# A change to a kernel

A Trainium2 kernel in Tile for eight cores. Each change is traced through the code before it is run; then its result is given, and at the end why.

## The inputs

From the reference program:

~~~python
kernel_name = 'mk_adj_ffn_d1_adj_r2_41131b'
~~~

The reference program's inputs, by name, type and shape, before any split over the cores:

~~~text
x: bfloat16 [1354, 256]
adj: bfloat16 [1354, 1354]
L0_gnn_W_sa: bfloat16 [256, 256]
L0_gnn_a_sa: bfloat16 [1, 512]
L0_gnn_W_gcnb: bfloat16 [256, 256]
L0_gnn_b_gcnb: bfloat16 [256]
L0_gnn_Wa: bfloat16 [1, 512]
L0_gnn_ba: bfloat16 [1]
L0_gnn_Wb: bfloat16 [1, 512]
L0_gnn_bb: bfloat16 [1]
L0_ffn_gate_w: bfloat16 [256, 16]
L0_ffn_routing_bias: bfloat16 [16]
L0_ffn_w1: bfloat16 [16, 256, 1365]
L0_ffn_w2: bfloat16 [16, 256, 1365]
L0_ffn_w3: bfloat16 [16, 1365, 256]
L0_ffn_sw1: bfloat16 [256, 1365]
L0_ffn_sw2: bfloat16 [256, 1365]
L0_ffn_sw3: bfloat16 [1365, 256]
~~~

## The kernel

This version passes the check below. Parts that the changes do not touch are left out, as marked.

~~~python
import concourse.bass as bass
from concourse import mybir
from concourse.masks import make_identity
BF = mybir.dt.bfloat16
F32 = mybir.dt.float32
ALU = mybir.AluOpType
ACT = mybir.ActivationFunctionType
AX = mybir.AxisListType
N, D, H, E = 1354, 256, 1365, 16
NT, LAST = 11, 74
OWN, HALF = 170, 85
HT = [128] * 10 + [85]
S, HS, NP, BIG, DUM = 216, 108, 5, 16384.0, 1360
TAB = DUM + S
FL = 340
PL = 256 + 16 + 4
U32, I32 = mybir.dt.uint32, mybir.dt.int32
ET = mybir.EngineType
def input_shard_spec():
    return {}
def kernel(tc, ins, outs):
    nc = tc.nc
    out = outs[0]
    x, adj = ins["x"], ins["adj"]
    with tc.sbuf_pool(name="const", bufs=1) as cp, \
         tc.sbuf_pool(name="work", bufs=2) as wp, \
         tc.sbuf_pool(name="wts", bufs=1) as wt:
        xa = cp.tile([128, NT, D], BF, name="xa")
# ... lines 29 to 33 left out
        xo = cp.tile([HALF, 2, D], BF, name="xo")
        nc.scalar.dma_start(out=xo[:], in_=x[bass.ds(start, OWN), :].rearrange("(h p) d -> p h d", p=HALF))
        ao = cp.tile([HALF, 2, N], BF, name="ao")
        nc.scalar.dma_start(out=ao[:], in_=adj[bass.ds(start, OWN), :].rearrange("(h p) d -> p h d", p=HALF))
        wsa = cp.tile([128, 2, D], BF, name="wsa")
        nc.scalar.dma_start(out=wsa[:], in_=ins["L0_gnn_W_sa"].rearrange("(k p) d -> p k d", p=128))
        prow = cp.tile([12, 128], BF, name="prow")
        for i, nm in enumerate(("L0_gnn_a_sa", "L0_gnn_Wa", "L0_gnn_Wb")):
            nc.sync.dma_start(out=prow[4 * i:4 * i + 4, :], in_=ins[nm].rearrange("o (k p) -> (o k) p", p=128))
        wgc = cp.tile([128, 2, D], BF, name="wgc")
        nc.sync.dma_start(out=wgc[:], in_=ins["L0_gnn_W_gcnb"].rearrange("(k p) d -> p k d", p=128))
        bgc = cp.tile([HALF, D], BF, name="bgc")
        nc.sync.dma_start(out=bgc[:], in_=ins["L0_gnn_b_gcnb"].rearrange("(o d) -> o d", o=1).to_broadcast([HALF, D]))
        bab = cp.tile([HALF, 2], BF, name="bab")
        nc.sync.dma_start(out=bab[:, 0:1], in_=ins["L0_gnn_ba"].rearrange("(o d) -> o d", o=1).to_broadcast([HALF, 1]))
        nc.sync.dma_start(out=bab[:, 1:2], in_=ins["L0_gnn_bb"].rearrange("(o d) -> o d", o=1).to_broadcast([HALF, 1]))
        gw = cp.tile([128, 2, E], BF, name="gw")
        nc.sync.dma_start(out=gw[:], in_=ins["L0_ffn_gate_w"].rearrange("(k p) e -> p k e", p=128))
        rb = cp.tile([HALF, E], BF, name="rb")
        nc.sync.dma_start(out=rb[:], in_=ins["L0_ffn_routing_bias"].rearrange("(o d) -> o d", o=1).to_broadcast([HALF, E]))
        ident = cp.tile([128, 128], BF, name="ident")
        make_identity(nc, ident[:])
        ident32 = cp.tile([128, 128], F32, name="ident32")
        nc.vector.tensor_copy(out=ident32[:], in_=ident[:])
        mhalf = cp.tile([128, 13], F32, name="mhalf")
        nc.vector.memset(mhalf[:], -0.5)
        ones = cp.tile([128, 128], BF, name="ones")
        nc.vector.memset(ones[:], 1.0)
        st = cp.tile([128, 13, 6], F32, name="st")
        nc.vector.memset(st[:], 1.0)
        W = []
        for j in range(3):
            W.append((wt.tile([128, 2, H], BF, name=f"w1_{j}"), wt.tile([128, 2, H], BF, name=f"w2_{j}"), wt.tile([128, 11, D], BF, name=f"w3_{j}")))
        W += W[0:3]
        def load_expert(j, e, behind=None):
# ... lines 69 to 77 left out
            if behind is not None:
                for d, b in zip(ds[:3], [behind] + ds):
                    tc.add_manual_dep(d.ins, b.ins.name, mybir.DependencyInfo(mybir.DependencyClass.Sync, mybir.DependencyReason.DATA), reason="rows first")
# ... lines 81 to 83 left out
        ohs = cp.tile([128, NP, E], F32, name="ohs")
        offs = cp.tile([128, NP], F32, name="offs")
        gio = cp.tile([128, 8, 3], F32, name="gio")
        nc.gpsimd.iota(gio[:], pattern=[[1, 8], [8, 3]], base=0, channel_multiplier=0, allow_small_or_imprecise_dtypes=True)
        g3 = cp.tile([128, 3], F32, name="g3")
        nc.vector.tensor_copy(out=g3[:], in_=gio[:, bass.ds(pid, 1), :].rearrange("p o j -> p (o j)"))
        eio = cp.tile([128, E], F32, name="eio")
        nc.gpsimd.iota(eio[:], pattern=[[1, E]], base=0, channel_multiplier=0, allow_small_or_imprecise_dtypes=True)
        eoh = cp.tile([128, 2, E], F32, name="eoh")
        nc.gpsimd.iota(eoh[:], pattern=[[-1, 2], [1, E]], base=0, channel_multiplier=0, allow_small_or_imprecise_dtypes=True)
        c2 = cp.tile([128, 1], F32, name="c2")
# ... lines 95 to 97 left out
        iof = cp.tile([128, S], F32, name="iof")
        nc.gpsimd.iota(iof[:], pattern=[[1, S]], base=0, channel_multiplier=0, allow_small_or_imprecise_dtypes=True)
        iob = cp.tile([128, S], BF, name="iob")
        nc.vector.tensor_copy(out=iob[:], in_=iof[:])
        one16 = cp.tile([128, E], F32, name="one16")
        nc.vector.memset(one16[:], 1.0)
        ndum = cp.tile([HS, 2], F32, name="ndum")
        nc.gpsimd.iota(ndum[:], pattern=[[-HS, 2]], base=-DUM, channel_multiplier=-1, allow_small_or_imprecise_dtypes=True)
        onesm = cp.tile([HALF, 128], BF, name="onesm")
        nc.vector.memset(onesm[:], 1.0)
        um = cp.tile([HALF, 128], BF, name="um")
        nc.vector.memset(um[:], 1.0)
        nc.gpsimd.affine_select(out=um[:], in_=um[:], pattern=[[1, 128]], compare_op=ALU.is_gt, fill=0.0, base=0, channel_multiplier=-1)
        valid = cp.tile([HALF, 16], BF, name="valid")
# ... lines 112 to 114 left out
        mine = cp.tile([HALF, 2, PL], BF, name="mine")
        auf = cp.tile([HALF, 2, 2], F32, name="auf")
# ... lines 117 to 121 left out
        M = cp.tile([HALF, 17, E], BF, name="M")
        nc.vector.memset(M[:, 16, :], 0.0)
        tab = nc.dram_tensor("tab", [TAB, PL], BF)
        acc = nc.dram_tensor("acc", [TAB, D], BF)
        zero = cp.tile([HALF, 4, PL], BF, name="zero")
# ... lines 127 to 130 left out
        nc.sync.dma_start(out=tab[DUM:TAB, :].rearrange("(p k) d -> p k d", k=3), in_=zero[:72, 0:3, :])
        gp = tc.psum_pool(name="gp", bufs=1)
        with gp as gp:
            rows = [128] * 10 + [LAST]
            rr = cp.tile([128, 13], F32, name="rr")
            nbs = cp.tile([128, 13], F32, name="nbs")
            def norm_consts(st, rr, nbs, lo, hi, p=128):
                n = hi - lo
                dd = wp.tile([128, 13], F32, tag="ln_d")
                sm = wp.tile([128, 13], F32, tag="ln_s")
                vv = wp.tile([128, 13], F32, tag="ln_v")
                nc.vector.tensor_tensor(out=dd[:p, :n], in0=st[:p, lo:hi, 1], in1=st[:p, lo:hi, 4], op=ALU.subtract)
                nc.vector.tensor_tensor(out=vv[:p, :n], in0=st[:p, lo:hi, 2], in1=st[:p, lo:hi, 5], op=ALU.add)
                nc.vector.scalar_tensor_tensor(out=dd[:p, :n], in0=dd[:p, :n], scalar=64.0, in1=dd[:p, :n], op0=ALU.mult, op1=ALU.mult)
                nc.vector.tensor_tensor(out=vv[:p, :n], in0=vv[:p, :n], in1=dd[:p, :n], op=ALU.add)
                nc.vector.tensor_scalar(out=vv[:p, :n], in0=vv[:p, :n], scalar1=1.0 / D, scalar2=1e-5, op0=ALU.mult, op1=ALU.add)
                nc.gpsimd.tensor_tensor(out=rr[:p, lo:hi], in0=vv[:p, :n], in1=mhalf[:p, :n], op=ALU.pow)
                nc.vector.tensor_tensor(out=sm[:p, :n], in0=st[:p, lo:hi, 1], in1=st[:p, lo:hi, 4], op=ALU.add)
                nc.vector.scalar_tensor_tensor(out=nbs[:p, lo:hi], in0=sm[:p, :n], scalar=-0.5, in1=rr[:p, lo:hi], op0=ALU.mult, op1=ALU.mult)
            def normalize(eng, out, src, k, r, rr=rr, nbs=nbs):
                if eng is nc.scalar:
                    nc.scalar.activation(out=out, in_=src, func=ACT.Identity, scale=rr[:r, k:k + 1], bias=nbs[:r, k:k + 1])
                else:
                    eng.tensor_scalar(out=out, in0=src, scalar1=rr[:r, k:k + 1], scalar2=nbs[:r, k:k + 1], op0=ALU.mult, op1=ALU.add)
            xn = cp.tile([128, NT, D], BF, name="xn")
            xno = cp.tile([HALF, 2, D], BF, name="xno")
            for k in range(3):
                nc.vector.bn_stats(out=st[:, 2 + k, :], in_=xa[:, k, :])
            for h in range(2):
                nc.vector.bn_stats(out=st[:HALF, h, :], in_=xo[:, h, :])
            for k in range(3, 6):
                nc.vector.bn_stats(out=st[:, 2 + k, :], in_=xa[:, k, :])
            norm_consts(st, rr, nbs, 0, 8)
            for k in range(6, NT):
                nc.vector.bn_stats(out=st[:rows[k], 2 + k, :], in_=xa[:rows[k], k, :])
            for h in range(2):
                normalize(nc.vector, xno[:, h, :], xo[:, h, :], h, HALF)
            norm_consts(st, rr, nbs, 8, 13)
            pv = gp.tile([128, 512], F32, name="pv")
            nc.vector.memset(pv[:, 0:32], 0.0)
            pvb = gp.tile([128, 12], BF, tag="tr", bufs=3)
            nc.tensor.transpose(pvb[:], prow[:], ident[:12, :12])
            cols = cp.tile([128, 3, 2, 2], BF, name="cols")
            nc.vector.tensor_copy(out=cols[:].rearrange("p a b c -> p (a b c)"), in_=pvb[:])
            pw = gp.tile([128, 2, D], BF, tag="tr", bufs=3)
# ... lines 176 to 178 left out
            wT = cp.tile([128, 2, D], BF, name="wT")
            nc.scalar.copy(out=wT[:], in_=pw[:])
            for k in range(2):
                for q in range(2):
                    nc.tensor.matmul(pv[:, 2 * k:2 * k + 2], lhsT=wT[:, q, k * 128:(k + 1) * 128], rhs=cols[:, 0, :, q], start=(q == 0), stop=(q == 1))
            vb = cp.tile([128, 2, 2], BF, name="vb")
            nc.vector.tensor_copy(out=vb[:].rearrange("p k s -> p (k s)"), in_=pv[:, 0:4])
            vlb = cp.tile([128, 2, 128], BF, name="vlb")
            nc.vector.tensor_copy(out=vlb[:], in_=vb[:, :, 0:1].to_broadcast([128, 2, 128]))
            xT0 = cp.tile([128, 2 * NT, 128], BF, name="xT0")
            for g in range(3):
                pt = gp.tile([128, 8, 128], BF, tag="tr", bufs=3)
                n = 8 if g < 2 else 6
                for i in range(n):
                    k, q = divmod(8 * g + i, 2)
# ... lines 194 to 196 left out
                if g == 2:
                    nc.scalar.copy(out=xT0[:, 20:22, :LAST], in_=pt[:, 4:6, :LAST])
            aT = cp.tile([128, NT, OWN], BF, name="aT")
            for ks in (range(0, 5), range(5, 10), range(10, 11)):
                pt = gp.tile([128, 5, 2, 86], BF, tag="tr", bufs=3)
                n, r = len(ks), rows[ks[0]]
                for k in ks:
                    for h in range(2):
                        nc.tensor.transpose(pt[:r, k - ks[0], h, :HALF], ao[:, h, k * 128:k * 128 + r], ident[:HALF, :HALF])
                ev = nc.vector.tensor_copy if ks[0] == 5 else nc.scalar.copy
                ev(out=aT[:r, ks[0]:ks[0] + n, :].rearrange("p k (h i) -> p k h i", h=2), in_=pt[:r, :n, :, :HALF])
            xoT = cp.tile([128, 2, OWN], BF, name="xoT")
            pt = gp.tile([128, 2, 2, 86], BF, tag="tr", bufs=3)
            for k in range(2):
                for h in range(2):
                    nc.tensor.transpose(pt[:, k, h, :HALF], xno[:, h, k * 128:(k + 1) * 128], ident[:HALF, :HALF])
            nc.vector.tensor_copy(out=xoT[:].rearrange("p k (h i) -> p k h i", h=2), in_=pt[:, :, :, :HALF])
            psl = gp.tile([128, OWN], F32, name="psl")
            for k in range(2):
                nc.tensor.matmul(psl[:], lhsT=vlb[:, k, :], rhs=xoT[:, k, :], start=(k == 0), stop=(k == 1))
            for k in range(2):
                nc.tensor.matmul(pv[:, 4:5], lhsT=ones[:], rhs=vb[:, k, 1:2], start=(k == 0), stop=(k == 1))
            vs = cp.tile([128, 1], F32, name="vs")
            nc.vector.tensor_copy(out=vs[:], in_=pv[:, 4:5])
            sr = cp.tile([128, NT], F32, name="sr")
            psr = pv[:, 16:32]
            for lo, hi in ((0, 6), (6, NT)):
                for k in range(lo, hi):
                    for q in range(2):
                        nc.tensor.matmul(psr[:rows[k], k:k + 1], lhsT=xT0[:, 2 * k + q, :rows[k]], rhs=vb[:, q, 1:2], start=(q == 0), stop=(q == 1))
                nc.vector.tensor_tensor(out=sr[:, lo:hi], in0=psr[:, lo:hi], in1=rr[:, 2 + lo:2 + hi], op=ALU.mult)
                nc.vector.scalar_tensor_tensor(out=sr[:, lo:hi], in0=nbs[:, 2 + lo:2 + hi], scalar=vs[:], in1=sr[:, lo:hi], op0=ALU.mult, op1=ALU.add)
            for k in range(NT):
                normalize(nc.scalar if k in (0, 2, 4) else nc.vector, xn[:rows[k], k, :], xa[:rows[k], k, :], 2 + k, rows[k])
            sc = cp.tile([128, NT, OWN], F32, name="sc")
            ex = cp.tile([128, NT, OWN], BF, name="ex")
            eT = cp.tile([128, NT, OWN], BF, name="eT")
            for lo, hi in ((0, 3), (3, 6), (6, 9), (9, 10), (10, 11)):
                r = rows[lo]
                for k in range(lo, hi):
                    nc.scalar.activation(out=sc[:r, k, :], in_=psl[:r], func=ACT.Identity, bias=sr[:r, k:k + 1])
                nc.vector.scalar_tensor_tensor(out=sc[:r, lo:hi, :], in0=sc[:r, lo:hi, :], scalar=0.01, in1=sc[:r, lo:hi, :], op0=ALU.mult, op1=ALU.max)
                nc.scalar.activation(out=ex[:r, lo:hi, :], in_=sc[:r, lo:hi, :], func=ACT.Exp, scale=-1.0)
                nc.vector.scalar_tensor_tensor(out=eT[:r, lo:hi, :], in0=aT[:r, lo:hi, :], scalar=0.0, in1=ex[:r, lo:hi, :], op0=ALU.not_equal, op1=ALU.mult)
            gT = cp.tile([128, 2, OWN], BF, name="gT")
            hT0 = cp.tile([128, 2, OWN], BF, name="hT0")
            for mat, dst, nm in ((aT, gT, "pag"), (eT, hT0, "peg")):
                pg2 = gp.tile([128, 2, OWN], F32, name=nm)
                for q in range(2):
                    for k in range(NT):
                        nc.tensor.matmul(pg2[:, q, :], lhsT=xn[:rows[k], k, q * 128:(q + 1) * 128], rhs=mat[:rows[k], k, :], start=(k == 0), stop=(k == NT - 1))
                nc.scalar.copy(out=dst[:], in_=pg2[:])
            pm = gp.tile([HALF, 64], F32, name="pm")
            for h in range(2):
                hs = slice(h * HALF, (h + 1) * HALF)
                for k in range(4):
                    nc.tensor.matmul(pm[:, 2 * h:2 * h + 2], lhsT=(gT[:, k, hs] if k < 2 else xoT[:, k - 2, hs]), rhs=cols[:, 1:3].rearrange("p a b c -> p a (b c)")[:, :, k], start=(k == 0), stop=(k == 3))
            for h in range(2):
                for k in range(NT):
                    nc.tensor.matmul(pm[:, 8 + h:9 + h], lhsT=eT[:rows[k], k, h * HALF:(h + 1) * HALF], rhs=ones[:rows[k], 0:1], start=(k == 0), stop=(k == NT - 1))
            pb = gp.tile([HALF, 2, D], F32, tag="tr", bufs=3)
            for h in range(2):
                for k in range(2):
                    nc.tensor.matmul(pb[:, h, :], lhsT=gT[:, k, h * HALF:(h + 1) * HALF], rhs=wgc[:, k, :], start=(k == 0), stop=(k == 1))
            pa = gp.tile([HALF, 2, D], F32, tag="tr", bufs=3)
            for h in range(2):
                for k in range(2):
                    nc.tensor.matmul(pa[:, h, :], lhsT=hT0[:, k, h * HALF:(h + 1) * HALF], rhs=wsa[:, k, :], start=(k == 0), stop=(k == 1))
            g = cp.tile([HALF, 2, 2], F32, name="g")
            nc.vector.tensor_tensor(out=g[:], in0=pm[:, 0:4].rearrange("p (h c) -> p h c", c=2), in1=bab[:].unsqueeze(1).to_broadcast([HALF, 2, 2]), op=ALU.add)
            nc.scalar.activation(out=g[:], in_=g[:], func=ACT.Tanh, scale=0.5)
            nc.vector.tensor_scalar(out=g[:], in0=g[:], scalar1=0.5, scalar2=0.5, op0=ALU.mult, op1=ALU.add)
            den = cp.tile([HALF, 2], F32, name="den")
            nc.vector.tensor_scalar(out=den[:], in0=pm[:, 8:10], scalar1=1e-5, scalar2=None, op0=ALU.add)
            nc.vector.reciprocal(out=den[:], in_=den[:])
            nc.vector.tensor_tensor(out=den[:], in0=den[:], in1=g[:, :, 0], op=ALU.mult)
            x5 = cp.tile([HALF, 2, D], F32, name="x5")
            nc.vector.tensor_scalar(out=x5[:], in0=xo[:], scalar1=0.5, scalar2=None, op0=ALU.add)
            zb = cp.tile([HALF, 2, D], F32, name="zb")
            nc.vector.tensor_tensor(out=zb[:], in0=pb[:], in1=bgc[:].unsqueeze(1).to_broadcast([HALF, 2, D]), op=ALU.add)
            y = cp.tile([HALF, 2, D], F32, name="y")
            xn2 = cp.tile([HALF, 2, D], F32, name="xn2")
            w = cp.tile([HALF, 2, E], F32, name="w")
            st2 = cp.tile([HALF, 2, 6], F32, name="st2")
            rr2 = cp.tile([HALF, 2], F32, name="rr2")
            nbs2 = cp.tile([HALF, 2], F32, name="nbs2")
            for h in range(2):
                nc.scalar.activation(out=zb[:, h, :], in_=zb[:, h, :], func=ACT.Identity, scale=g[:, h, 1:2])
            for h in range(2):
                nc.vector.scalar_tensor_tensor(out=zb[:, h, :], in0=pa[:, h, :], scalar=den[:, h:h + 1], in1=zb[:, h, :], op0=ALU.mult, op1=ALU.add)
                nc.scalar.activation(out=zb[:, h, :], in_=zb[:, h, :], func=ACT.Tanh, scale=0.5)
                nc.vector.scalar_tensor_tensor(out=y[:, h, :], in0=zb[:, h, :], scalar=0.5, in1=x5[:, h, :], op0=ALU.mult, op1=ALU.add)
                nc.vector.bn_stats(out=st2[:, h, :], in_=y[:, h, :])
            norm_consts(st2, rr2, nbs2, 0, 2, HALF)
            normalize(nc.vector, xn2[:, 0, :], y[:, 0, :], 0, HALF, rr2, nbs2)
            normalize(nc.scalar, xn2[:, 1, :], y[:, 1, :], 1, HALF, rr2, nbs2)
            xT = cp.tile([128, 2, OWN], BF, name="xT")
            xT32 = cp.tile([128, 2, OWN], F32, name="xT32")
            pt = gp.tile([128, 2, OWN], F32, tag="tr", bufs=3)
            for h in range(2):
                for k in range(2):
                    nc.tensor.transpose(pt[:, k, h * HALF:(h + 1) * HALF], xn2[:, h, k * 128:(k + 1) * 128], ident32[:HALF, :HALF])
            nc.vector.tensor_copy(out=xT32[:], in_=pt[:])
            nc.scalar.copy(out=xT[:], in_=pt[:])
            gw32 = cp.tile([128, 2, E], F32, name="gw32")
            nc.gpsimd.tensor_copy(out=gw32[:], in_=gw[:])
            for h in range(2):
                for k in range(2):
                    nc.tensor.matmul(pm[:, 16 + E * h:16 + E * (h + 1)], lhsT=xT32[:, k, h * HALF:(h + 1) * HALF], rhs=gw32[:, k, :], start=(k == 0), stop=(k == 1))
            lg = cp.tile([HALF, 2, E], F32, name="lg")
            nc.vector.tensor_tensor(out=lg[:], in0=pm[:, 16:48].rearrange("p (h e) -> p h e", e=E), in1=rb[:].unsqueeze(1).to_broadcast([HALF, 2, E]), op=ALU.add)
            m8 = cp.tile([HALF, 2, 8], F32, name="m8")
            for h in range(2):
                nc.vector.max(out=m8[:, h, :], in_=lg[:, h, :])
            exg = cp.tile([HALF, 2, E], F32, name="exg")
            nc.vector.tensor_tensor(out=exg[:], in0=lg[:], in1=m8[:, :, 0:1].to_broadcast([HALF, 2, E]), op=ALU.subtract)
            last_exp = nc.scalar.activation(out=exg[:], in_=exg[:], func=ACT.Exp)
            nc.vector.tensor_tensor(out=lg[:], in0=lg[:], in1=m8[:, :, 3:4].to_broadcast([HALF, 2, E]), op=ALU.is_ge)
            nc.vector.tensor_tensor(out=exg[:], in0=exg[:], in1=lg[:], op=ALU.mult)
            sm = cp.tile([HALF, 2], F32, name="sm")
            nc.vector.reduce_sum(out=sm[:], in_=exg[:], axis=AX.X)
            nc.vector.reciprocal(out=sm[:], in_=sm[:])
            nc.gpsimd.tensor_copy(out=mine[:, :, 0:D], in_=xn2[:])
            nc.vector.tensor_tensor(out=mine[:, :, D:D + E], in0=exg[:], in1=sm[:].unsqueeze(2).to_broadcast([HALF, 2, E]), op=ALU.mult)
        pp = tc.psum_pool(name="ps", bufs=2)
        man = tc.manual_schedule(engines={ET.PE, ET.DVE, ET.Activation, ET.Pool})
        with pp as pp, man:
            every = cp.tile([HALF, 8, 2, PL], BF, name="every")
# ... lines 325 to 329 left out
            nc.sync.dma_start(out=tab[0:DUM, :].rearrange("(s p) d -> p s d", p=HALF), in_=ev)
            def steps(gen, n=100):
                for _ in range(n):
                    if next(gen, True):
                        break
            def ffn_a(j, xt, n, fill=iter(()), per=0, hooks={}):
                w1, w2, w3 = W[j]
                hT = wp.tile([128, 11, S], BF, tag="hT")
                for t0 in range(0, 11, 2):
                    ts = list(range(t0, min(t0 + 2, 11)))
                    m, nt = HT[t0], len(ts)
                    pa = pp.tile([128, 2, S], F32, tag="a")
                    pb = pp.tile([128, 2, S], F32, tag="b")
# ... lines 343 to 346 left out
                    sg = wp.tile([128, 2, S], F32, tag="sg", bufs=2)
# ... lines 348 to 352 left out
            def ffn_b(j, hT, n, h):
                w3 = W[j][2]
                r = n // 2
                po = pp.tile([128, D], F32, tag="o")
                for t in range(11):
                    m = HT[t]
                    nc.tensor.matmul(po[:r], lhsT=hT[:m, t, h * r:(h + 1) * r], rhs=w3[:m, t, :], start=(t == 0), stop=(t == 10))
                return po
            yb = cp.tile([HALF, 2, D], BF, name="yb")
            hTs = ffn_a(0, xT, OWN)
            nc.vector.scalar_tensor_tensor(out=M[:, 0:16, :], in0=ev[:, :, D:D + E], scalar=0.0, in1=valid[:].unsqueeze(2).to_broadcast([HALF, 16, E]), op0=ALU.is_gt, op1=ALU.mult)
            prk = pp.tile([128, 17, E], F32, tag="tr")
# ... lines 365 to 367 left out
            Z = cp.tile([HALF, 16, E], F32, name="Z")
            nc.vector.scalar_tensor_tensor(out=Z[:], in0=prk[:HALF, 0:16, :], scalar=-BIG, in1=M[:, 0:16, :], op0=ALU.add, op1=ALU.mult)
            tot = cp.tile([128, E], F32, name="tot")
            nc.scalar.copy(out=tot[:], in_=prk[:, 16, :])
            eji = cp.tile([128, 3], I32, name="eji")
            def blocks():
                nb = cp.tile([128, E], F32, name="nb")
# ... lines 375 to 380 left out
                incl = cp.tile([128, E], F32, name="incl")
                nc.vector.tensor_tensor_scan(out=incl[:], data0=one16[:], data1=nb[:], initial=0.0, op0=ALU.mult, op1=ALU.add)
                yield
                excl = cp.tile([128, E], F32, name="excl")
# ... lines 385 to 387 left out
                lo = cp.tile([128, 3, E], F32, name="lo")
# ... lines 389 to 395 left out
                ej = cp.tile([128, 3], F32, name="ej")
# ... lines 397 to 402 left out
                b0 = cp.tile([128, 3], F32, name="b0")
# ... lines 404 to 412 left out
            def pick(j, eng):
                zs = wp.tile([HALF, 16, E], F32, tag="zs")
                eng.tensor_tensor(out=zs[:], in0=Z[:], in1=ohs[:HALF, j:j + 1, :].to_broadcast([HALF, 16, E]), op=ALU.mult)
                return zs
            def rows(j, zs):
                q = wp.tile([HALF, 16], F32, tag="q")
                nc.vector.reduce_sum(out=q[:], in_=zs[:], axis=AX.X)
                yield
                nc.vector.tensor_scalar(out=q[:], in0=q[:], scalar1=offs[:HALF, j:j + 1], scalar2=None, op0=ALU.add)
                pos[j]["q"] = q
                yield
            def index(j, pr, c, fetch):
                rs = wp.tile([HS, 2, c + 3], F32, tag="rs%d" % c)
                nc.vector.tensor_copy(out=rs[:], in_=pr[:])
                rid = wp.tile([HS, 2], F32, tag="rid")
                nc.vector.scalar_tensor_tensor(out=rid[:], in0=rs[:, :, c], scalar=float(HALF), in1=rs[:, :, c + 1], op0=ALU.mult, op1=ALU.add)
                dm = wp.tile([HS, 2], F32, tag="dm")
                nc.vector.scalar_tensor_tensor(out=dm[:], in0=rs[:, :, c + 2], scalar=-1.0, in1=ndum[:], op0=ALU.add, op1=ALU.mult)
                ri = wp.tile([HS, 2], I32, tag="ri", bufs=3)
                nc.vector.tensor_tensor(out=ri[:], in0=rid[:], in1=dm[:], op=ALU.add)
                pos[j].update(ri=ri, rs=rs)
                if fetch:
                    xg = wp.tile([HS, 2, PL], BF, tag="xg", bufs=3)
# ... lines 436 to 438 left out
            def onehot(j, zs, pool):
# ... lines 440 to 443 left out
                hh = wp.tile([HALF, 16, 2], F32, tag="hh")
                nc.vector.tensor_scalar(out=hh[:, :, 1], in0=q[:], scalar1=float(HS), scalar2=None, op0=ALU.is_ge)
                yield
                qi = wp.tile([HALF, 16], F32, tag="qi")
                nc.vector.scalar_tensor_tensor(out=qi[:], in0=hh[:, :, 1], scalar=-float(HS), in1=q[:], op0=ALU.mult, op1=ALU.add)
                A = wp.tile([HALF, 16, HS], BF, tag="A")
# ... lines 450 to 454 left out
                rb = wp.tile([HALF, 16, 2, 3], BF, tag="rb")
# ... lines 456 to 461 left out
            def locate(j):
                A, rb = pos[j]["A"], pos[j]["rb"]
                pr = pp.tile([HS, 2, 3], F32, tag="tr")
                for n, s in enumerate(pos[j]["order"]):
                    nc.tensor.matmul(pr[:].rearrange("p h c -> p (h c)"), lhsT=A[:, s, :], rhs=rb[:, s].rearrange("p h c -> p (h c)"), start=(n == 0), stop=(n == 15))
                index(j, pr, 0, True)
            def weights(j):
                w16 = pos[j]["xg"][:, :, D:D + E] if j else pos[j]["rs"][:, :, 0:E]
                wv = wp.tile([HS, 2, E], F32, tag="wv")
                nc.vector.tensor_tensor(out=wv[:], in0=w16, in1=ohs[:HS, j:j + 1, :].to_broadcast([HS, 2, E]), op=ALU.mult)
                ws = wp.tile([HS, 2], F32, tag="ws", bufs=3)
                nc.vector.reduce_sum(out=ws[:], in_=wv[:], axis=AX.X)
                pos[j].update(ws=ws, ys=wp.tile([HS, 2, D], BF, tag="ys", name="ys"))
            def flip(j):
                xg = pos[j]["xg"]
                xt = wp.tile([128, 2, S], BF, tag="xtg")
                pt = pp.tile([128, 2, S], BF, tag="tr")
                for h in range(2):
                    for k in range(2):
                        nc.tensor.transpose(pt[:, k, h * HS:(h + 1) * HS], xg[:, h, k * 128:(k + 1) * 128], ident[:HS, :HS])
                nc.scalar.copy(out=xt[:], in_=pt[:])
                return xt
            def put(j, h, po):
                ys, ri = pos[j]["ys"], pos[j]["ri"]
                nc.scalar.activation(out=ys[:, h, :], in_=po[:HS], func=ACT.Copy, scale=pos[j]["ws"][:, h:h + 1])
                d = nc.gpsimd.indirect_dma_start(out=acc[:, :], out_offset=bass.IndirectOffsetOnAxis(ap=ri[:, h:h + 1].bitcast(U32), axis=0), in_=ys[:, h, :], in_offset=None, compute_op=ALU.add)
                pos[j]["d%d" % h] = d
                if h:
                    tc.declare_no_dep(d.ins, pos[j]["d0"].ins, reason="disjoint rows")
# ... lines 491 to 495 left out
            P = wp.tile([HALF, 16, S], BF, tag="P", bufs=1)
# ... lines 497 to 499 left out
            px = [pp.tile([128, S], F32, tag="tr", name="px") for _ in range(2)]
# ... lines 501 to 507 left out
            xt = wp.tile([128, 2, S], BF, tag="xtg")
            nc.vector.tensor_copy(out=xt[:, 0, :], in_=px[0][:])
            nc.scalar.copy(out=xt[:, 1, :], in_=px[1][:])
            pos_s.append(ffn_b(0, hTs, OWN, 1))
            def load_dynamic(j):
                e = nc.values_load(eji[0:1, j - 2:j - 1], engines=[ET.SP], min_val=0, max_val=E - 1)
                load_expert(j + 1, e, pos[j - 1]["g"])
            def own():
                for h in range(2):
                    nc.vector.tensor_tensor(out=yb[:, h, :], in0=pos_s[h][:HALF], in1=y[:, h, :], op=ALU.add)
                nc.sync.dma_start(out=acc[bass.ds(pid * OWN, OWN), :].rearrange("(h p) d -> p h d", p=HALF), in_=yb[:])
            def first():
                steps(f1)
                locate(1)
            def zero_rows():
                pr = pp.tile([HS, 2, E + 3], F32, tag="tr")
                for h in range(2):
                    for s in range(16):
                        nc.tensor.matmul(pr[:, h, :], lhsT=P[:, s, h * HS:(h + 1) * HS], rhs=ev[:, s, D:D + E + 3], start=(s == 0), stop=(s == 15))
                index(0, pr, E, False)
# ... lines 528 to 554 left out
            gat = cp.tile([128, 8, FL], BF, name="gat")
            shard = cp.tile([128, FL], BF, name="shard")
# ... lines 557 to 568 left out
~~~

## The check

Each version is built for the chip and then run in the instruction-level simulator with its race detector on. The run must end, and the outputs must be finite and agree with the reference within bounds. A version can fail by a data race, a semaphore race, a deadlock, NaN or inf, wrong values, a read of memory that it has not written, or a refusal by the build. The simulator fills memory that was never written with NaN and refuses most reads of bytes that still belong to an earlier tile. Tile gives a tile its slot at its first write; tiles of one tag take their slots in the order in which the code first writes them, while other ready work may be reordered; a deadlock over slots is found when the kernel is built. The race detector takes semaphore waits and drains, with what follows from them, as order. Queue order serves between TensorE's matmuls and transposes, except in the row-tile case below; on another engine it does not order a compute instruction's write after an earlier compute instruction's read, whatever the distance. It also counts as data races, when nothing orders them, two engines on one PSUM bank and 32-partition quadrant, reads included; two matmuls from different row tiles of one tiling mode into one bank and quadrant; and two Pool instructions in which different Q7 cores both read or both write the same 16 partitions, the cores being counted from each operand's start partition. A wait on an engine's compute instruction covers its earlier compute instructions. Most reads of SBUF or PSUM bytes last written under another tensor's name are refused, padding included.

## Change 1, to the kernel above

~~~diff
--- before.py
+++ after.py
@@ -59,6 +59,8 @@
         nc.vector.memset(mhalf[:], -0.5)
         ones = cp.tile([128, 128], BF, name="ones")
         nc.vector.memset(ones[:], 1.0)
+        wz = cp.tile([128, 512], BF, name="wz")
+        nc.vector.memset(wz[:], 0.0)
         st = cp.tile([128, 13, 6], F32, name="st")
         nc.vector.memset(st[:], 1.0)
         W = []
@@ -130,14 +132,18 @@
         nc.sync.dma_start(out=acc[DUM:TAB, :].rearrange("(p k) d -> p k d", k=3), in_=zero[:72, 0:3, 0:D])
         nc.sync.dma_start(out=tab[DUM:TAB, :].rearrange("(p k) d -> p k d", k=3), in_=zero[:72, 0:3, :])
         gp = tc.psum_pool(name="gp", bufs=1)
-        with gp as gp:
+        man0 = tc.manual_schedule(engines={ET.PE, ET.DVE, ET.Activation, ET.Pool})
+        with gp as gp, man0:
             rows = [128] * 10 + [LAST]
+            idle = gp.tile([128, 512], F32, name="idle")
+            def warm(n):
+                for _ in range(n):
+                    nc.tensor.matmul(idle[:], lhsT=ones[:], rhs=wz[:], start=True, stop=True)
             rr = cp.tile([128, 13], F32, name="rr")
             nbs = cp.tile([128, 13], F32, name="nbs")
-            def norm_consts(st, rr, nbs, lo, hi, p=128):
+            def norm_a(st, rr, lo, hi, p=128):
                 n = hi - lo
                 dd = wp.tile([128, 13], F32, tag="ln_d")
-                sm = wp.tile([128, 13], F32, tag="ln_s")
                 vv = wp.tile([128, 13], F32, tag="ln_v")
                 nc.vector.tensor_tensor(out=dd[:p, :n], in0=st[:p, lo:hi, 1], in1=st[:p, lo:hi, 4], op=ALU.subtract)
                 nc.vector.tensor_tensor(out=vv[:p, :n], in0=st[:p, lo:hi, 2], in1=st[:p, lo:hi, 5], op=ALU.add)
@@ -145,6 +151,9 @@
                 nc.vector.tensor_tensor(out=vv[:p, :n], in0=vv[:p, :n], in1=dd[:p, :n], op=ALU.add)
                 nc.vector.tensor_scalar(out=vv[:p, :n], in0=vv[:p, :n], scalar1=1.0 / D, scalar2=1e-5, op0=ALU.mult, op1=ALU.add)
                 nc.gpsimd.tensor_tensor(out=rr[:p, lo:hi], in0=vv[:p, :n], in1=mhalf[:p, :n], op=ALU.pow)
+            def norm_b(st, rr, nbs, lo, hi, p=128):
+                n = hi - lo
+                sm = wp.tile([128, 13], F32, tag="ln_s")
                 nc.vector.tensor_tensor(out=sm[:p, :n], in0=st[:p, lo:hi, 1], in1=st[:p, lo:hi, 4], op=ALU.add)
                 nc.vector.scalar_tensor_tensor(out=nbs[:p, lo:hi], in0=sm[:p, :n], scalar=-0.5, in1=rr[:p, lo:hi], op0=ALU.mult, op1=ALU.mult)
             def normalize(eng, out, src, k, r, rr=rr, nbs=nbs):
@@ -154,39 +163,29 @@
                     eng.tensor_scalar(out=out, in0=src, scalar1=rr[:r, k:k + 1], scalar2=nbs[:r, k:k + 1], op0=ALU.mult, op1=ALU.add)
             xn = cp.tile([128, NT, D], BF, name="xn")
             xno = cp.tile([HALF, 2, D], BF, name="xno")
+            pv = gp.tile([128, 512], F32, name="pv")
+            nc.vector.memset(pv[:, 0:32], 0.0)
+            psr = pv[:, 16:32]
+            pm = pv[:HALF, 64:128]
+            warm(8)
             for k in range(3):
                 nc.vector.bn_stats(out=st[:, 2 + k, :], in_=xa[:, k, :])
-            for h in range(2):
-                nc.vector.bn_stats(out=st[:HALF, h, :], in_=xo[:, h, :])
-            for k in range(3, 6):
-                nc.vector.bn_stats(out=st[:, 2 + k, :], in_=xa[:, k, :])
-            norm_consts(st, rr, nbs, 0, 8)
-            for k in range(6, NT):
-                nc.vector.bn_stats(out=st[:rows[k], 2 + k, :], in_=xa[:rows[k], k, :])
-            for h in range(2):
-                normalize(nc.vector, xno[:, h, :], xo[:, h, :], h, HALF)
-            norm_consts(st, rr, nbs, 8, 13)
-            pv = gp.tile([128, 512], F32, name="pv")
-            nc.vector.memset(pv[:, 0:32], 0.0)
             pvb = gp.tile([128, 12], BF, tag="tr", bufs=3)
             nc.tensor.transpose(pvb[:], prow[:], ident[:12, :12])
-            cols = cp.tile([128, 3, 2, 2], BF, name="cols")
-            nc.vector.tensor_copy(out=cols[:].rearrange("p a b c -> p (a b c)"), in_=pvb[:])
             pw = gp.tile([128, 2, D], BF, tag="tr", bufs=3)
             for k in range(2):
                 for q in range(2):
                     nc.tensor.transpose(pw[:, q, k * 128:(k + 1) * 128], wsa[:, k, q * 128:(q + 1) * 128], ident[:])
             wT = cp.tile([128, 2, D], BF, name="wT")
             nc.scalar.copy(out=wT[:], in_=pw[:])
-            for k in range(2):
-                for q in range(2):
-                    nc.tensor.matmul(pv[:, 2 * k:2 * k + 2], lhsT=wT[:, q, k * 128:(k + 1) * 128], rhs=cols[:, 0, :, q], start=(q == 0), stop=(q == 1))
-            vb = cp.tile([128, 2, 2], BF, name="vb")
-            nc.vector.tensor_copy(out=vb[:].rearrange("p k s -> p (k s)"), in_=pv[:, 0:4])
-            vlb = cp.tile([128, 2, 128], BF, name="vlb")
-            nc.vector.tensor_copy(out=vlb[:], in_=vb[:, :, 0:1].to_broadcast([128, 2, 128]))
+            cols = cp.tile([128, 3, 2, 2], BF, name="cols")
+            nc.scalar.copy(out=cols[:].rearrange("p a b c -> p (a b c)"), in_=pvb[:])
+            for h in range(2):
+                nc.vector.bn_stats(out=st[:HALF, h, :], in_=xo[:, h, :])
+            for k in range(3, 6):
+                nc.vector.bn_stats(out=st[:, 2 + k, :], in_=xa[:, k, :])
             xT0 = cp.tile([128, 2 * NT, 128], BF, name="xT0")
-            for g in range(3):
+            def flip_x(g):
                 pt = gp.tile([128, 8, 128], BF, tag="tr", bufs=3)
                 n = 8 if g < 2 else 6
                 for i in range(n):
@@ -196,128 +195,193 @@
                 nc.scalar.copy(out=xT0[:, 8 * g:8 * g + nf, :], in_=pt[:, :nf, :])
                 if g == 2:
                     nc.scalar.copy(out=xT0[:, 20:22, :LAST], in_=pt[:, 4:6, :LAST])
+            flip_x(0)
+            norm_a(st, rr, 0, 8)
+            for k in range(2):
+                for q in range(2):
+                    nc.tensor.matmul(pv[:, 2 * k:2 * k + 2], lhsT=wT[:, q, k * 128:(k + 1) * 128], rhs=cols[:, 0, :, q], start=(q == 0), stop=(q == 1))
+            flip_x(1)
+            vb = cp.tile([128, 2, 2], BF, name="vb")
+            nc.vector.tensor_copy(out=vb[:].rearrange("p k s -> p (k s)"), in_=pv[:, 0:4])
+            vlb = cp.tile([128, 2, 128], BF, name="vlb")
+            nc.vector.tensor_copy(out=vlb[:], in_=vb[:, :, 0:1].to_broadcast([128, 2, 128]))
+            for k in range(2):
+                nc.tensor.matmul(pv[:, 4:5], lhsT=ones[:], rhs=vb[:, k, 1:2], start=(k == 0), stop=(k == 1))
+            vs = cp.tile([128, 1], F32, name="vs")
+            nc.vector.tensor_copy(out=vs[:], in_=pv[:, 4:5])
+            for k in range(6, NT):
+                nc.vector.bn_stats(out=st[:rows[k], 2 + k, :], in_=xa[:rows[k], k, :])
+            flip_x(2)
+            norm_b(st, rr, nbs, 0, 8)
+            norm_a(st, rr, 8, 13)
+            for h in range(2):
+                normalize(nc.vector, xno[:, h, :], xo[:, h, :], h, HALF)
             aT = cp.tile([128, NT, OWN], BF, name="aT")
-            for ks in (range(0, 5), range(5, 10), range(10, 11)):
+            def flip_a(ks, copy):
                 pt = gp.tile([128, 5, 2, 86], BF, tag="tr", bufs=3)
                 n, r = len(ks), rows[ks[0]]
                 for k in ks:
                     for h in range(2):
                         nc.tensor.transpose(pt[:r, k - ks[0], h, :HALF], ao[:, h, k * 128:k * 128 + r], ident[:HALF, :HALF])
-                ev = nc.vector.tensor_copy if ks[0] == 5 else nc.scalar.copy
-                ev(out=aT[:r, ks[0]:ks[0] + n, :].rearrange("p k (h i) -> p k h i", h=2), in_=pt[:r, :n, :, :HALF])
+                copy(out=aT[:r, ks[0]:ks[0] + n, :].rearrange("p k (h i) -> p k h i", h=2), in_=pt[:r, :n, :, :HALF])
+            sr = cp.tile([128, NT], F32, name="sr")
+            s99 = cp.tile([128, NT], F32, name="s99")
+            s01 = cp.tile([128, NT], F32, name="s01")
+            def s_right(lo, hi):
+                nc.vector.tensor_tensor(out=sr[:, lo:hi], in0=psr[:, lo:hi], in1=rr[:, 2 + lo:2 + hi], op=ALU.mult)
+                nc.vector.scalar_tensor_tensor(out=sr[:, lo:hi], in0=nbs[:, 2 + lo:2 + hi], scalar=vs[:], in1=sr[:, lo:hi], op0=ALU.mult, op1=ALU.add)
+                nc.vector.tensor_scalar(out=s99[:, lo:hi], in0=sr[:, lo:hi], scalar1=0.99, scalar2=None, op0=ALU.mult)
+                nc.vector.tensor_scalar(out=s01[:, lo:hi], in0=sr[:, lo:hi], scalar1=-0.01, scalar2=None, op0=ALU.mult)
+            def xv(lo, hi):
+                for k in range(lo, hi):
+                    for q in range(2):
+                        nc.tensor.matmul(psr[:rows[k], k:k + 1], lhsT=xT0[:, 2 * k + q, :rows[k]], rhs=vb[:, q, 1:2], start=(q == 0), stop=(q == 1))
+            flip_a(range(0, 5), nc.scalar.copy)
+            xv(0, 6)
             xoT = cp.tile([128, 2, OWN], BF, name="xoT")
             pt = gp.tile([128, 2, 2, 86], BF, tag="tr", bufs=3)
             for k in range(2):
                 for h in range(2):
                     nc.tensor.transpose(pt[:, k, h, :HALF], xno[:, h, k * 128:(k + 1) * 128], ident[:HALF, :HALF])
-            nc.vector.tensor_copy(out=xoT[:].rearrange("p k (h i) -> p k h i", h=2), in_=pt[:, :, :, :HALF])
+            nc.scalar.copy(out=xoT[:].rearrange("p k (h i) -> p k h i", h=2), in_=pt[:, :, :, :HALF])
             psl = gp.tile([128, OWN], F32, name="psl")
             for k in range(2):
                 nc.tensor.matmul(psl[:], lhsT=vlb[:, k, :], rhs=xoT[:, k, :], start=(k == 0), stop=(k == 1))
-            for k in range(2):
-                nc.tensor.matmul(pv[:, 4:5], lhsT=ones[:], rhs=vb[:, k, 1:2], start=(k == 0), stop=(k == 1))
-            vs = cp.tile([128, 1], F32, name="vs")
-            nc.vector.tensor_copy(out=vs[:], in_=pv[:, 4:5])
-            sr = cp.tile([128, NT], F32, name="sr")
-            psr = pv[:, 16:32]
-            for lo, hi in ((0, 6), (6, NT)):
-                for k in range(lo, hi):
-                    for q in range(2):
-                        nc.tensor.matmul(psr[:rows[k], k:k + 1], lhsT=xT0[:, 2 * k + q, :rows[k]], rhs=vb[:, q, 1:2], start=(q == 0), stop=(q == 1))
-                nc.vector.tensor_tensor(out=sr[:, lo:hi], in0=psr[:, lo:hi], in1=rr[:, 2 + lo:2 + hi], op=ALU.mult)
-                nc.vector.scalar_tensor_tensor(out=sr[:, lo:hi], in0=nbs[:, 2 + lo:2 + hi], scalar=vs[:], in1=sr[:, lo:hi], op0=ALU.mult, op1=ALU.add)
-            for k in range(NT):
-                normalize(nc.scalar if k in (0, 2, 4) else nc.vector, xn[:rows[k], k, :], xa[:rows[k], k, :], 2 + k, rows[k])
-            sc = cp.tile([128, NT, OWN], F32, name="sc")
+            l99 = cp.tile([128, OWN], F32, name="l99")
+            nc.scalar.activation(out=l99[:], in_=psl[:], func=ACT.Copy, scale=0.99)
+            s_right(0, 6)
+            flip_a(range(5, 10), nc.vector.tensor_copy)
+            xv(6, NT)
+            for h in range(2):
+                for k in range(2):
+                    nc.tensor.matmul(pm[:, 12 + h:13 + h], lhsT=xoT[:, k, h * HALF:(h + 1) * HALF], rhs=vb[:, k, 0:1], start=(k == 0), stop=(k == 1))
+            flip_a(range(10, 11), nc.scalar.copy)
+            for k in range(9, NT):
+                normalize(nc.gpsimd, xn[:rows[k], k, :], xa[:rows[k], k, :], 2 + k, rows[k])
+            un = cp.tile([128, NT, OWN], F32, name="un")
             ex = cp.tile([128, NT, OWN], BF, name="ex")
             eT = cp.tile([128, NT, OWN], BF, name="eT")
-            for lo, hi in ((0, 3), (3, 6), (6, 9), (9, 10), (10, 11)):
+            def relu_s(lo, hi):
+                for k in range(lo, hi):
+                    r = rows[k]
+                    nc.vector.tensor_scalar(out=un[:r, k, :], in0=l99[:r], scalar1=s99[:r, k:k + 1], scalar2=0.0, op0=ALU.add, op1=ALU.max)
+                    nc.scalar.activation(out=ex[:r, k, :], in_=un[:r, k, :], func=ACT.Exp, scale=-1.0, bias=s01[:r, k:k + 1])
+            def mask(lo, hi):
                 r = rows[lo]
+                nc.vector.scalar_tensor_tensor(out=eT[:r, lo:hi, :], in0=aT[:r, lo:hi, :], scalar=0.0, in1=ex[:r, lo:hi, :], op0=ALU.not_equal, op1=ALU.mult)
+            pag = gp.tile([128, 2, OWN], F32, name="pag")
+            peg = gp.tile([128, 2, OWN], F32, name="peg")
+            def agg(dst, mat, q, lo, hi):
                 for k in range(lo, hi):
-                    nc.scalar.activation(out=sc[:r, k, :], in_=psl[:r], func=ACT.Identity, bias=sr[:r, k:k + 1])
-                nc.vector.scalar_tensor_tensor(out=sc[:r, lo:hi, :], in0=sc[:r, lo:hi, :], scalar=0.01, in1=sc[:r, lo:hi, :], op0=ALU.mult, op1=ALU.max)
-                nc.scalar.activation(out=ex[:r, lo:hi, :], in_=sc[:r, lo:hi, :], func=ACT.Exp, scale=-1.0)
-                nc.vector.scalar_tensor_tensor(out=eT[:r, lo:hi, :], in0=aT[:r, lo:hi, :], scalar=0.0, in1=ex[:r, lo:hi, :], op0=ALU.not_equal, op1=ALU.mult)
+                    nc.tensor.matmul(dst[:, q, :], lhsT=xn[:rows[k], k, q * 128:(q + 1) * 128], rhs=mat[:rows[k], k, :], start=(k == 0), stop=(k == NT - 1))
+            relu_s(0, 3)
+            for k in range(0, 3):
+                normalize(nc.vector, xn[:, k, :], xa[:, k, :], 2 + k, 128)
+            relu_s(3, 6)
+            norm_b(st, rr, nbs, 8, 13)
+            s_right(6, NT)
+            mask(0, 3)
+            relu_s(6, NT)
+            for k in range(3, 6):
+                normalize(nc.vector, xn[:, k, :], xa[:, k, :], 2 + k, 128)
+            agg(pag, aT, 0, 0, 6)
+            mask(3, 6)
+            for k in range(6, 9):
+                normalize(nc.vector, xn[:, k, :], xa[:, k, :], 2 + k, 128)
+            agg(pag, aT, 0, 6, NT)
+            agg(pag, aT, 1, 0, NT)
             gT = cp.tile([128, 2, OWN], BF, name="gT")
+            nc.scalar.copy(out=gT[:], in_=pag[:])
+            mask(6, 10)
+            mask(10, 11)
+            agg(peg, eT, 0, 0, NT)
             hT0 = cp.tile([128, 2, OWN], BF, name="hT0")
-            for mat, dst, nm in ((aT, gT, "pag"), (eT, hT0, "peg")):
-                pg2 = gp.tile([128, 2, OWN], F32, name=nm)
-                for q in range(2):
-                    for k in range(NT):
-                        nc.tensor.matmul(pg2[:, q, :], lhsT=xn[:rows[k], k, q * 128:(q + 1) * 128], rhs=mat[:rows[k], k, :], start=(k == 0), stop=(k == NT - 1))
-                nc.scalar.copy(out=dst[:], in_=pg2[:])
-            pm = gp.tile([HALF, 64], F32, name="pm")
+            nc.scalar.copy(out=hT0[:, 0, :], in_=peg[:, 0, :])
+            agg(peg, eT, 1, 0, NT)
+            nc.vector.tensor_copy(out=hT0[:, 1, :], in_=peg[:, 1, :])
             for h in range(2):
                 hs = slice(h * HALF, (h + 1) * HALF)
                 for k in range(4):
                     nc.tensor.matmul(pm[:, 2 * h:2 * h + 2], lhsT=(gT[:, k, hs] if k < 2 else xoT[:, k - 2, hs]), rhs=cols[:, 1:3].rearrange("p a b c -> p a (b c)")[:, :, k], start=(k == 0), stop=(k == 3))
-            for h in range(2):
+            pb = gp.tile([HALF, 2, D], F32, tag="tr", bufs=3)
+            for h in range(2):
+                for k in range(2):
+                    nc.tensor.matmul(pb[:, h, :], lhsT=gT[:, k, h * HALF:(h + 1) * HALF], rhs=wgc[:, k, :], start=(k == 0), stop=(k == 1))
+            pa = [gp.tile([HALF, D], F32, tag="tr", bufs=3, name="pa") for _ in range(2)]
+            for h in range(2):
+                for k in range(2):
+                    nc.tensor.matmul(pa[h][:], lhsT=hT0[:, k, h * HALF:(h + 1) * HALF], rhs=wsa[:, k, :], start=(k == 0), stop=(k == 1))
                 for k in range(NT):
                     nc.tensor.matmul(pm[:, 8 + h:9 + h], lhsT=eT[:rows[k], k, h * HALF:(h + 1) * HALF], rhs=ones[:rows[k], 0:1], start=(k == 0), stop=(k == NT - 1))
-            pb = gp.tile([HALF, 2, D], F32, tag="tr", bufs=3)
-            for h in range(2):
-                for k in range(2):
-                    nc.tensor.matmul(pb[:, h, :], lhsT=gT[:, k, h * HALF:(h + 1) * HALF], rhs=wgc[:, k, :], start=(k == 0), stop=(k == 1))
-            pa = gp.tile([HALF, 2, D], F32, tag="tr", bufs=3)
-            for h in range(2):
-                for k in range(2):
-                    nc.tensor.matmul(pa[:, h, :], lhsT=hT0[:, k, h * HALF:(h + 1) * HALF], rhs=wsa[:, k, :], start=(k == 0), stop=(k == 1))
             g = cp.tile([HALF, 2, 2], F32, name="g")
+            den = cp.tile([HALF, 2], F32, name="den")
+            eps = cp.tile([HALF, 2], F32, name="eps")
+            nc.scalar.activation(out=eps[:], in_=pm[:, 12:14], func=ACT.Exp, scale=0.01)
             nc.vector.tensor_tensor(out=g[:], in0=pm[:, 0:4].rearrange("p (h c) -> p h c", c=2), in1=bab[:].unsqueeze(1).to_broadcast([HALF, 2, 2]), op=ALU.add)
             nc.scalar.activation(out=g[:], in_=g[:], func=ACT.Tanh, scale=0.5)
-            nc.vector.tensor_scalar(out=g[:], in0=g[:], scalar1=0.5, scalar2=0.5, op0=ALU.mult, op1=ALU.add)
-            den = cp.tile([HALF, 2], F32, name="den")
-            nc.vector.tensor_scalar(out=den[:], in0=pm[:, 8:10], scalar1=1e-5, scalar2=None, op0=ALU.add)
-            nc.vector.reciprocal(out=den[:], in_=den[:])
-            nc.vector.tensor_tensor(out=den[:], in0=den[:], in1=g[:, :, 0], op=ALU.mult)
-            x5 = cp.tile([HALF, 2, D], F32, name="x5")
-            nc.vector.tensor_scalar(out=x5[:], in0=xo[:], scalar1=0.5, scalar2=None, op0=ALU.add)
             zb = cp.tile([HALF, 2, D], F32, name="zb")
             nc.vector.tensor_tensor(out=zb[:], in0=pb[:], in1=bgc[:].unsqueeze(1).to_broadcast([HALF, 2, D]), op=ALU.add)
+            nc.vector.tensor_scalar(out=g[:], in0=g[:], scalar1=0.5, scalar2=0.5, op0=ALU.mult, op1=ALU.add)
+            x5 = cp.tile([HALF, 2, D], F32, name="x5")
             y = cp.tile([HALF, 2, D], F32, name="y")
-            xn2 = cp.tile([HALF, 2, D], F32, name="xn2")
-            w = cp.tile([HALF, 2, E], F32, name="w")
             st2 = cp.tile([HALF, 2, 6], F32, name="st2")
             rr2 = cp.tile([HALF, 2], F32, name="rr2")
             nbs2 = cp.tile([HALF, 2], F32, name="nbs2")
-            for h in range(2):
-                nc.scalar.activation(out=zb[:, h, :], in_=zb[:, h, :], func=ACT.Identity, scale=g[:, h, 1:2])
-            for h in range(2):
-                nc.vector.scalar_tensor_tensor(out=zb[:, h, :], in0=pa[:, h, :], scalar=den[:, h:h + 1], in1=zb[:, h, :], op0=ALU.mult, op1=ALU.add)
+            yT = cp.tile([128, 2, OWN], F32, name="yT")
+            for h in range(2):
+                nc.scalar.activation(out=zb[:, h, :], in_=zb[:, h, :], func=ACT.Copy, scale=g[:, h, 1:2])
+            nc.vector.tensor_scalar(out=x5[:], in0=xo[:], scalar1=0.5, scalar2=None, op0=ALU.add)
+            gw32 = cp.tile([128, 2, E], F32, name="gw32")
+            nc.gpsimd.tensor_copy(out=gw32[:], in_=gw[:])
+            for k in range(2):
+                nc.tensor.matmul(pm[:, 48:64], lhsT=ones[:, 0:HALF], rhs=gw[:, k, :], start=(k == 0), stop=(k == 1))
+            csb = cp.tile([HALF, E], F32, name="csb")
+            nc.vector.tensor_copy(out=csb[:], in_=pm[:, 48:64])
+            warm(3)
+            for h in range(2):
+                nc.vector.scalar_tensor_tensor(out=den[:, h:h + 1], in0=eps[:, h:h + 1], scalar=1e-5, in1=pm[:, 8 + h:9 + h], op0=ALU.mult, op1=ALU.add)
+                nc.vector.reciprocal(out=den[:, h:h + 1], in_=den[:, h:h + 1])
+                nc.vector.tensor_tensor(out=den[:, h:h + 1], in0=den[:, h:h + 1], in1=g[:, h, 0:1], op=ALU.mult)
+                nc.vector.scalar_tensor_tensor(out=zb[:, h, :], in0=pa[h][:], scalar=den[:, h:h + 1], in1=zb[:, h, :], op0=ALU.mult, op1=ALU.add)
                 nc.scalar.activation(out=zb[:, h, :], in_=zb[:, h, :], func=ACT.Tanh, scale=0.5)
+            for h in range(2):
+                hs = slice(h * HALF, (h + 1) * HALF)
                 nc.vector.scalar_tensor_tensor(out=y[:, h, :], in0=zb[:, h, :], scalar=0.5, in1=x5[:, h, :], op0=ALU.mult, op1=ALU.add)
                 nc.vector.bn_stats(out=st2[:, h, :], in_=y[:, h, :])
-            norm_consts(st2, rr2, nbs2, 0, 2, HALF)
-            normalize(nc.vector, xn2[:, 0, :], y[:, 0, :], 0, HALF, rr2, nbs2)
-            normalize(nc.scalar, xn2[:, 1, :], y[:, 1, :], 1, HALF, rr2, nbs2)
-            xT = cp.tile([128, 2, OWN], BF, name="xT")
-            xT32 = cp.tile([128, 2, OWN], F32, name="xT32")
-            pt = gp.tile([128, 2, OWN], F32, tag="tr", bufs=3)
-            for h in range(2):
+                pt = gp.tile([128, 2, HALF], F32, tag="tr", bufs=3)
                 for k in range(2):
-                    nc.tensor.transpose(pt[:, k, h * HALF:(h + 1) * HALF], xn2[:, h, k * 128:(k + 1) * 128], ident32[:HALF, :HALF])
-            nc.vector.tensor_copy(out=xT32[:], in_=pt[:])
-            nc.scalar.copy(out=xT[:], in_=pt[:])
-            gw32 = cp.tile([128, 2, E], F32, name="gw32")
-            nc.gpsimd.tensor_copy(out=gw32[:], in_=gw[:])
-            for h in range(2):
+                    nc.tensor.transpose(pt[:, k, :], y[:, h, k * 128:(k + 1) * 128], ident32[:HALF, :HALF])
+                nc.scalar.copy(out=yT[:, :, hs], in_=pt[:])
                 for k in range(2):
-                    nc.tensor.matmul(pm[:, 16 + E * h:16 + E * (h + 1)], lhsT=xT32[:, k, h * HALF:(h + 1) * HALF], rhs=gw32[:, k, :], start=(k == 0), stop=(k == 1))
+                    nc.tensor.matmul(pm[:, 16 + E * h:16 + E * (h + 1)], lhsT=yT[:, k, hs], rhs=gw32[:, k, :], start=(k == 0), stop=(k == 1))
+                warm(2)
+            norm_a(st2, rr2, 0, 2, HALF)
+            norm_b(st2, rr2, nbs2, 0, 2, HALF)
             lg = cp.tile([HALF, 2, E], F32, name="lg")
-            nc.vector.tensor_tensor(out=lg[:], in0=pm[:, 16:48].rearrange("p (h e) -> p h e", e=E), in1=rb[:].unsqueeze(1).to_broadcast([HALF, 2, E]), op=ALU.add)
+            exg = cp.tile([HALF, 2, E], F32, name="exg")
             m8 = cp.tile([HALF, 2, 8], F32, name="m8")
             for h in range(2):
+                nc.vector.scalar_tensor_tensor(out=lg[:, h, :], in0=csb[:], scalar=nbs2[:, h:h + 1], in1=rb[:], op0=ALU.mult, op1=ALU.add)
+            normalize(nc.scalar, mine[:, 0, 0:D], y[:, 0, :], 0, HALF, rr2, nbs2)
+            for h in range(2):
+                nc.vector.scalar_tensor_tensor(out=lg[:, h, :], in0=pm[:, 16 + E * h:16 + E * (h + 1)], scalar=rr2[:, h:h + 1], in1=lg[:, h, :], op0=ALU.mult, op1=ALU.add)
+            for h in range(2):
                 nc.vector.max(out=m8[:, h, :], in_=lg[:, h, :])
-            exg = cp.tile([HALF, 2, E], F32, name="exg")
             nc.vector.tensor_tensor(out=exg[:], in0=lg[:], in1=m8[:, :, 0:1].to_broadcast([HALF, 2, E]), op=ALU.subtract)
             last_exp = nc.scalar.activation(out=exg[:], in_=exg[:], func=ACT.Exp)
             nc.vector.tensor_tensor(out=lg[:], in0=lg[:], in1=m8[:, :, 3:4].to_broadcast([HALF, 2, E]), op=ALU.is_ge)
+            normalize(nc.vector, mine[:, 1, 0:D], y[:, 1, :], 1, HALF, rr2, nbs2)
             nc.vector.tensor_tensor(out=exg[:], in0=exg[:], in1=lg[:], op=ALU.mult)
             sm = cp.tile([HALF, 2], F32, name="sm")
             nc.vector.reduce_sum(out=sm[:], in_=exg[:], axis=AX.X)
             nc.vector.reciprocal(out=sm[:], in_=sm[:])
-            nc.gpsimd.tensor_copy(out=mine[:, :, 0:D], in_=xn2[:])
             nc.vector.tensor_tensor(out=mine[:, :, D:D + E], in0=exg[:], in1=sm[:].unsqueeze(2).to_broadcast([HALF, 2, E]), op=ALU.mult)
+            xT = cp.tile([128, 2, OWN], BF, name="xT")
+            pt = gp.tile([128, 2, 2, 86], BF, tag="tr", bufs=3)
+            for h in range(2):
+                for k in range(2):
+                    nc.tensor.transpose(pt[:, k, h, :HALF], mine[:, h, k * 128:(k + 1) * 128], ident[:HALF, :HALF])
+            nc.vector.tensor_copy(out=xT[:].rearrange("p k (h i) -> p k h i", h=2), in_=pt[:, :, :, :HALF])
         pp = tc.psum_pool(name="ps", bufs=2)
         man = tc.manual_schedule(engines={ET.PE, ET.DVE, ET.Activation, ET.Pool})
         with pp as pp, man:
~~~

### Trace

1. Hunks in diff order.
- Hunk 1 adds `wz` [128,512] BF, memset to 0.
- Hunk 2 opens `man0`, adds PSUM tile `idle` and `warm`, and splits `norm_consts` into `norm_a` (writes `rr`) and `norm_b` (writes `nbs`).
- Hunk 3 moves `pv` up, makes `psr` and `pm` slices of it, and reorders statistics, `cols` and `wT`. `flip_x` becomes a function on tag `tr`.
- Hunk 4 reorders the attention part: `flip_a`, `s_right`, `xv`, new `l99`, `s99`, `s01`, `un`. It puts Pool normalisation on k = 9, 10, and adds `pag`, `peg`, `agg`, `eps`, split `pa`, `csb`, `yT`, logits from unnormalised `y`, `mine` written directly, and `xT` from `mine`.

2. PSUM space. Named tiles: `idle` 2048 B, `pv` 2048 B, `psl` 680 B, `pag` 1360 B and `peg` 1360 B take one bank each. Tag `tr` has three slots; its largest tiles, `[128, 8, 128]` BF and `[HALF, 2, D]` F32, are 2048 B. That is 5 + 3 = 8 banks, exactly the eight in the Trainium skill's "PSUM — Partial Sum Buffer". The old `pm` tile is gone, so the count closes.

3. Does `pm = pv[:HALF, 64:128]` break accumulation groups, since `start` clears bits over a whole bank? The same page says the clear covers bits, not data, so only an open group suffers. Groups on `pv` in PE order: columns 0:4 (q = 0, 1 adjacent), 4:5 (k = 0, 1 adjacent), `psr` columns (pairs), 76 and 77 (pairs), 64:68 (four in a row), 72 and 73 (eleven in a row), 112:128 (pair), 80:112 (pairs). Each stops before the next starts. For `pag`, `agg(pag, aT, 0, 0, 6)` is followed on PE directly by `agg(pag, aT, 0, 6, NT)`, so that group is not cut. No fault there.

4. Do slots of tag `tr` deadlock under the written order? Tiles: 1 `pvb`, 2 `pw`, 3–5 `flip_x` 0, 1, 2, 6 `flip_a(0..5)`, 7 the `xoT` one, 8 and 9 `flip_a`, 10 `pb`, 11 and 12 `pa`, 13 and 14 the `yT` ones, 15 the `xT` one. Tile 4 can take the slot of tile 2, last read by `nc.scalar.copy(out=wT[:]...` earlier. Tile 8 needs tile 5, copied inside `flip_x(2)`. Tile 13 needs `pb`, read by the `zb` add above. Tiles 14 and 15 need `pa[0]` and `pa[1]`, read in the `den` loop above. Every release precedes the next claim in code order.

5. Are the new formulas equal to the old ones? leaky(s) = 0.01s + 0.99·relu(s). With s = l + r, `un` = max(0.99l + 0.99r, 0), and `ex` = exp(-un - 0.01r). The missing factor exp(-0.01l) is constant per target row and leaves the ratio, except for the 1e-5, which becomes 1e-5·exp(0.01l): `eps` with `scalar=1e-5`. Here l comes from `pm[:, 12:14]`, xoT times `vb[:, k, 0:1]`. The values agree.

6. Logits: rr·(y@gw) + nbs·colsum(gw) + rb. `csb` is ones times `gw`, and `pm[:, 16:48]` holds y@gw32. This equals normalising first. Here `nbs2` is written by `norm_b(st2, rr2, nbs2, 0, 2, HALF)` before both uses.

7. First reads of the split statistics. Who writes `nbs`, column by column? It is a fresh tile with no memset printed, written only by `nbs[:p, lo:hi]` in `norm_b`. In order:
- `norm_b(st, rr, nbs, 0, 8)` writes columns 0..7.
- `norm_a(st, rr, 8, 13)` writes `rr` columns 8..12 and no `nbs`.
- `normalize(nc.vector, xno...)` reads columns 0 and 1: written.
- `s_right(0, 6)` reads `nbs[:, 2:8]`, columns 2..7: written.

8. Next comes `for k in range(9, NT): normalize(nc.gpsimd, xn[:rows[k], k, :], xa[:rows[k], k, :], 2 + k, rows[k])`. First trip k = 9: the else branch takes `scalar1=rr[:128, 11:12]`, `scalar2=nbs[:128, 11:12]`. Last trip k = 10: `nbs[:74, 12:13]`. Is there a writer of columns 11 and 12 above this line? The only one is `norm_b(st, rr, nbs, 8, 13)`, which stands after `relu_s(3, 6)`, well below.

9. Could Tile order the read behind that later write? Dependencies follow the traced order, so the later write is ordered after the read, not before it. `man0` also keeps Pool and DVE in written order. So the read finds bytes that nothing has written under this name; the pool `const` has one buffer and `nbs` its own place.

10. Consequence: `xn[:, 9, :]` and `xn[:74, 10, :]` are built from unwritten scalars. Carried on, NaN would enter `agg(pag, aT, 0, 6, NT)` and everything behind it. The root and earliest event is the Pool read of `nbs` columns 11 and 12.

11. Remaining places. `s_right(6, NT)` reads `nbs` columns 8..12 after the late `norm_b`: written. It reads `psr` column 10 on all 128 rows, of which matmuls write 74; `memset(pv[:, 0:32], 0.0)` covers the rest. `mask(10, 11)` uses r = 74. `relu_s` uses r = rows[k], so its 74-row tail stays inside written rows. Pool operands are all in SBUF. The `idle` bank is never read. The peg copy by ACT between two PE groups in one bank is same-tensor and is therefore serialised.

12. Weighing. One fault is certain on every schedule: the Pool normalisation of k = 9 and 10 takes `nbs` columns whose only writer comes later in the code. The forecast is a read of never-written memory; its visible face could also be NaN, a lesser alternative.

Verdict before the run: it reads memory that it has not written, or goes out of bounds (chance of passing: 3 in 100).

### Result

The version read memory that it had not written, or went out of bounds.

~~~text
concourse.bass_interp.WorkerFailure: Worker process crashed during simulation: 1 (exit code 1), 2 (exit code 1), 3 (exit code 1), 4 (exit code 1), 5 (exit code 1), 6 (exit code 1), 7 (exit code 1), 8 (exit code 1)
Worker 1 raised RuntimeError: Attempt to read data for sbuf tensor nbs_225 (id: 50) accessed memory that's uninitialized
(The other workers' errors are in this exception's `raised`, and on stderr.)
~~~

## Trying a fix

Steps 7 to 9 found this fault: the message's tensor `nbs_225` is `nbs`, whose columns 11 and 12 Pool reads for k = 9 and 10. A repair has to put `norm_b(st, rr, nbs, 8, 13)` before that loop; `norm_a(st, rr, 8, 13)` already precedes it.

~~~diff
--- before.py
+++ after.py
@@ -257,4 +257,5 @@
                     nc.tensor.matmul(pm[:, 12 + h:13 + h], lhsT=xoT[:, k, h * HALF:(h + 1) * HALF], rhs=vb[:, k, 0:1], start=(k == 0), stop=(k == 1))
             flip_a(range(10, 11), nc.scalar.copy)
+            norm_b(st, rr, nbs, 8, 13)
             for k in range(9, NT):
                 normalize(nc.gpsimd, xn[:rows[k], k, :], xa[:rows[k], k, :], 2 + k, rows[k])
@@ -279,5 +280,4 @@
                 normalize(nc.vector, xn[:, k, :], xa[:, k, :], 2 + k, 128)
             relu_s(3, 6)
-            norm_b(st, rr, nbs, 8, 13)
             s_right(6, NT)
             mask(0, 3)
~~~

Columns 8 to 12 of `nbs` are now written before the Pool loop, `s_right(6, NT)` and every later normalisation. The moved call needs only `st` and the `rr` columns from `norm_a`, both earlier in the code, so the written order of DVE and Pool closes no cycle. No tile or bank is added. What remains is a second fault behind the first, such as a wrong value in the rewritten logits or a refusal in left-out lines. Chance of passing: 86 in 100.

The patched version passed the check.

The run confirms that the reordered call clears the uninitialized read; the patched version was not run on a chip. The patch cures the fault and keeps the split and the Pool normalisation. It gives up some freedom on DVE: the moved `norm_b`, which needs the Pool's `rr` columns 8 to 12, now stands ahead of `relu_s(0, 3)`. The Pool loop could instead have been placed after the old `norm_b` call.

## Why change 1 failed

Of the writes to a tile, Tile makes a read in straight code wait only for those that stand before it in the traced order; a write that stands later is instead made to wait for the read. Before the change, one call of `norm_consts` wrote both `rr` and `nbs` for a column range, ahead of every normalisation that used it. By the code, a chip would be harmed too: it would use whatever lay in those SBUF bytes as the bias of `xn` in blocks 9 and 10 (not run).

The trace in hindsight. Steps 7 and 8 decided it, by their column-by-column account of `nbs`, and both hold. The message confirms the tile, though it gives no columns.

Step 1 miscounts the hunks: the diff has five. `norm_b` gets its own `def` in the third, and what the step calls hunks 3 and 4 are the fourth and fifth. Nothing in the verdict rests on that numbering.

Step 9 rested on Tile's dependency order, which the failing result bears out. The PSUM groups of step 3, the slots of step 4 and the formulas of steps 5 and 6 were left as they stood in the patched version, which passed in the simulator.

To carry over. When a helper that wrote two tiles is split into two calls that are then placed apart, list for each tile and column range the call that writes it, and check that every reader in the code stands after that call.
